# A change to a kernel

A Trainium2 kernel in raw Bass. Each change is traced through the code before it is run; then its result is given, and at the end why.

## The inputs

From the reference program:

~~~python
kernel_name = 'mk_flamingo_gated_d2_seqx_r8_2c9d9b'
~~~

The reference program's inputs, by name, type and shape:

~~~text
x: float32 [2, 512, 128]
ctx_768: float32 [2, 32, 96]
g_xattn: float32 [2]
g_ffn: float32 [2]
L0_xattn_ln1_g: float32 [128]
L0_xattn_ln1_b: float32 [128]
L0_xattn_ln2_g: float32 [96]
L0_xattn_ln2_b: float32 [96]
L0_xattn_Wq: float32 [128, 128]
L0_xattn_bq: float32 [128]
L0_xattn_Wk: float32 [96, 128]
L0_xattn_bk: float32 [128]
L0_xattn_Wv: float32 [96, 128]
L0_xattn_bv: float32 [128]
L0_xattn_Wo: float32 [128, 128]
L0_xattn_bo: float32 [128]
L0_ffn_router_w: float32 [8, 128]
L0_ffn_w1: float32 [8, 128, 128]
L0_ffn_w2: float32 [8, 128, 128]
L1_xattn_Wq: float32 [128, 512]
L1_xattn_Wk: float32 [96, 512]
L1_xattn_Wv: float32 [96, 512]
L1_xattn_Wo: float32 [512, 128]
L1_xattn_bo: float32 [128]
L1_ffn_w_gate: float32 [128, 8]
L1_ffn_b_gate: float32 [8]
L1_ffn_W1: float32 [8, 128, 512]
L1_ffn_b1: float32 [8, 512]
L1_ffn_W2: float32 [8, 512, 128]
L1_ffn_b2: float32 [8, 128]
~~~

## The kernel

This version passes the check below. Parts that the changes do not touch are left out, as marked.

~~~python
import concourse.bass as bass
from concourse import mybir
from contextlib import ExitStack
P = 128
EPS = 1e-05
HALF_RANGE = 2048
ALU = mybir.AluOpType
ACT = mybir.ActivationFunctionType
AX = mybir.AxisListType
F32 = mybir.dt.float32
F16 = mybir.dt.float16
I32 = mybir.dt.int32
# ... lines 13 to 17 left out
def offsets(table):
    at, out = 0, {}
# ... lines 20 to 23 left out
def gated_blocks_kernel(nc, A, out):
    B, N, D = A["x"].shape
    NC, DC = 32, 96
    K = N // P
    T = B * K
    J = B * NC
    X = 8
    H1, HD = 8, 64
    C1 = H1 * HD // P
    F1 = 512
    M1 = F1 // P
    TS = T + X - 1
    S = TS * P
# ... lines 37 to 40 left out
    SC0, SC1 = float(D) ** -0.5, float(HD) ** -0.5
    assert S <= HALF_RANGE
    with ExitStack() as ctx:
        def sb(name, shape, dt=F32):
            return ctx.enter_context(nc.sbuf_tensor(name, shape, dt))
        bank = [ctx.enter_context(nc.psum_tensor(f"bank{i}", [P, 512], F32)) for i in range(8)]
# ... lines 47 to 50 left out
        def E(name, rows=P):
            a, b = eo[name]
            return early[0:rows, a:b]
        def Lt(name, rows=P):
            a, b = lo_[name]
# ... lines 56 to 62 stand in the diff
        st = sb("stats", [P, T, 6])
        mv = sb("mean_var", [P, T, 2])
        va = sb("var_eps", [P, T])
# ... lines 66 to 74 stand in the diff
        cva = sb("ctx_var_eps", [J, 1])
        crs = sb("ctx_rstd", [J, 1])
        c2T = sb("ctx_normT", [DC, J])
# ... lines 78 to 99 stand in the diff
        pr = sb("probs", [P, 2, 512])
        pTh = sb("probsT_hi", [P, 2, 512], F16)
        pTl = sb("probsT_lo", [P, 2, 512], F16)
        mx = sb("row_max", [P, 2, 16])
        sm = sb("row_sum", [P, 2, 16])
        ri = sb("row_inv", [P, 2, 16])
        w0 = sb("w0", [P, 2, X * P])
        w0h = sb("w0_hi", [P, 2, X * P], F16)
        w0l = sb("w0_lo", [P, 2, X * P], F16)
        w1 = sb("w1", [P, 2, X * F1])
        w1h = sb("w1_hi", [P, 2, X * F1], F16)
        w1l = sb("w1_lo", [P, 2, X * F1], F16)
# ... lines 112 to 118 left out
        yg = sb("expert_out", [P, 2, 512])
        lg = sb("logits", [P, T, X])
# ... lines 121 to 126 left out
        gt = sb("expert_gate", [P, T, X])
        zs = sb("denom", [P, T])
# ... lines 129 to 136 left out
        base = sb("base", [P, X])
# ... lines 138 to 145 left out
        iotas = sb("slot_row", [P, S], F16)
        slotc = sb("slot_col", [P, TS])
        zh = sb("z_hi", [P, T, D], F16)
# ... lines 149 to 153 left out
        made = {}
        def s(name):
            if name not in made:
                made[name] = ctx.enter_context(nc.semaphore(name))
            return made[name]
        block = ctx.enter_context(nc.Block())
        def tok(a, b):
            return a[b].rearrange("(p k) d -> p k d", k=K)
        def half(t, b):
            return t[:, b * K:(b + 1) * K]
# ... lines 164 to 170 stand in the diff
        def on_pool(g, k):
            return k in ((), (), (1, 3, 5, 7), (1, 3, 5, 6, 7), range(T))[g]
# ... lines 173 to 177 left out
        def gather_onehot(eng, g, k):
            a, b = slots(g)
            return eng.tensor_scalar(G[:, k, a:b], iotas[:, a:b], pos[:, k:k + 1], None, ALU.is_equal)
# ... lines 181 to 186 stand in the diff
            sp.dma_start(half(x, 0), tok(A["x"], 0)).then_inc(s("x_in0"), 16)
            sp.dma_start(early[:, eo["wk0"][0]:], A["early"][:, eo["wk0"][0]:]).then_inc(s("weights0_in"), 16)
            sp.dma_start(half(x, 1), tok(A["x"], 1)).then_inc(s("x_in1"), 16)
            sp.dma_start(w0[:, :, :], A["w0"]).then_inc(s("w0_in"), 16)
            sp.dma_start(lay1[:, :, :], A["attn1"]).then_inc(s("attn1_in"), 16)
            sp.dma_start(late[:, :], A["late"]).then_inc(s("late_in"), 16)
            for i in range(2):
                sp.dma_start(w1[:, i, :], A["w1"][:, i, :]).then_inc(s(f"w1_in{i}"), 16)
            sp.dma_start(b12f[:, :], A["b12"]).then_inc(s("b12_in"), 16)
            for b in range(B):
                sp.wait_ge(s("x4"), b + 1)
                sp.dma_start(tok(out, b), half(x, b)).then_inc(s("stored"), 16)
            sp.wait_ge(s("stored"), 16 * B)
# ... lines 200 to 252 stand in the diff
            pool.wait_ge(s("pos"), 1)
            pool.wait_ge(s("w1_lo"), W1S)
# ... lines 255 to 259 left out
        def _(act):
            a = nc.scalar
            act.wait_ge(s("early_in"), 16)
            a.activation(tg[:, :], E("gates"), ACT.Tanh).then_inc(s("tanh"), 1)
# ... lines 264 to 322 stand in the diff
                act.wait_ge(s("gather_ps"), g + 1)
                if g >= 2:
                    act.wait_ge(s("h1_ps"), GROUPS[g - 2][1])
                a.copy(zsh[:, g % 2, 0:b0 - a0], bank[4 + g % 2][:, 0:b0 - a0]).then_inc(s("sorted_hi"), 1)
            sorted_hi(0)
            sorted_hi(1)
            for b in range(B):
                act.wait_ge(s("pos_ps"), b + 1)
                a.copy(posr[:, b * N:(b + 1) * N], bank[b][:, :]).then_inc(s("pos_row"), 1)
            def y1_hi(t):
# ... lines 333 to 335 left out
                a.copy(yhl[:, t % 2, 0, :], y1b[t % 2][:, 0:D]).then_inc(s("y1_hi"), 1)
# ... lines 337 to 347 left out
        def _(pe):
            mm, tr = nc.tensor.matmul, nc.tensor.transpose
            def mm3(out_ap, sh, sl, mh, ml, start=True, stop=True):
                mm(out_ap, sh, mh, start=start, stop=False, skip_group_check=True)
                mm(out_ap, sh, ml, start=False, stop=False, skip_group_check=True)
                return mm(out_ap, sl, mh, start=False, stop=stop, skip_group_check=True)
            pe.wait_ge(s("early_in"), 16)
            pe.wait_ge(s("cz"), 1)
            tr(bank[6][0:DC, 0:J], cz[:, :], ident[0:J, 0:J]).then_inc(s("ctx_tr"), 1)
# ... lines 357 to 359 left out
            mm(bank[7][:, J:2 * J], E("wv0", DC), c2T[:, :], start=True, stop=True).then_inc(s("kv0_ps"), 1)
            def transpose_z(i, b):
                pe.wait_ge(s("z"), i * B + b + 1)
# ... lines 363 to 388 stand in the diff
            for c in range(C1):
                last = mm(bank[4][:, 256 + c * J:256 + (c + 1) * J], lay1[0:DC, 2, c * P:(c + 1) * P], E("ctxT", DC), start=True, stop=True)
            last.then_inc(s("kv1_ps"), 1)
# ... lines 392 to 398 stand in the diff
            pe.wait_ge(s("kv1"), 1)
            for c in range(C1):
                last = mm(bank[5][:, c * P:(c + 1) * P], lay1[:, 0, c * P:(c + 1) * P], kb1[:, c], start=True, stop=True)
            last.then_inc(s("kq1_ps"), 1)
            for b in range(B):
# ... lines 404 to 487 stand in the diff
            for k in range(T):
                n = T - k
# ... lines 490 to 517 left out
            def up1(t):
# ... lines 519 to 524 left out
                for c in range(M1):
                    at = bass.ds(e * F1 + c * P, P)
# ... lines 527 to 531 left out
            def down1(t, e):
# ... lines 533 to 535 left out
                for c in range(M1):
                    at = bass.ds(e * F1 + c * P, P)
# ... lines 538 to 564 left out
        def _(dve):
            v = nc.vector
            step = [0]
            def link(ins):
                step[0] += 1
                ins.then_inc(s("dve_step"), 1)
                dve.wait_ge(s("dve_step"), step[0])
            def stats(i, b):
                for k in range(K):
                    last = v.bn_stats(st[:, b * K + k, :], x[:, b * K + k, :])
                link(last)
                for k in range(K):
                    last = v.bn_aggr(mv[:, b * K + k, :], st[:, b * K + k, :])
                link(last)
                if i == 0:
                    v.tensor_scalar(half(va, b), mv[:, b * K:(b + 1) * K, 1], 1.0 + EPS, EPS * EPS, ALU.mult, ALU.add).then_inc(s("var"), 1)
                else:
                    v.tensor_scalar(half(va, b), mv[:, b * K:(b + 1) * K, 1], EPS, None, ALU.add).then_inc(s("var"), 1)
            def apply(i, b):
                dve.wait_ge(s("rstd"), i * B + b + 1)
                for k in range(K):
                    t = b * K + k
                    last = v.tensor_scalar(z[:, t, :], x[:, t, :], mv[:, t, 0:1], rs[:, t:t + 1], ALU.subtract, ALU.mult)
                last.then_inc(s("z"), 1)
            def zT_lo(i, b):
                dve.wait_ge(s("zT_hi"), i * B + b + 1)
                v.tensor_tensor(zTl[:, b, :], bank[b][:, :], zTh[:, b, :], ALU.subtract).then_inc(s("zT_lo"), 1)
            def split(hi, lo, src):
                link(v.tensor_copy(hi, src))
                return v.tensor_tensor(lo, src, hi, ALU.subtract)
# ... lines 595 to 597 left out
            v.tensor_scalar(cva[:, :], cmv[:, 1:2], EPS, None, ALU.add).then_inc(s("cvar"), 1)
            dve.wait_ge(s("crstd"), 1)
            v.tensor_scalar(cz[:, :], E("ctx", J), cmv[:, 0:1], crs[:, 0:1], ALU.subtract, ALU.mult).then_inc(s("cz"), 1)
            dve.wait_ge(s("x_in0"), 16)
            stats(0, 0)
# ... lines 603 to 683 stand in the diff
                    link(v.tensor_tensor(half(lg, b), ps, Lt("b_gate").unsqueeze(1).to_broadcast(full), ALU.add))
                for k in range(K):
                    last = v.max(m8[:, b * K + k, :], lg[:, b * K + k, :])
                link(last)
                shift = lambda: v.tensor_tensor(half(ls, b), half(lg, b), bc(m8[:, b * K:(b + 1) * K, 0], full), ALU.subtract).then_inc(s("lshift"), 1)
                if i == 0:
                    shift()
                for k in range(K):
                    last = v.max_index(i8[:, b * K + k, :], m8[:, b * K + k, :], lg[:, b * K + k, :])
                link(last)
                which = Lt("iota8").unsqueeze(1).to_broadcast(full)
                if i == 1:
                    v.tensor_tensor(half(oh16, b), which, bc(i8[:, b * K:(b + 1) * K, 0], full), ALU.is_equal).then_inc(s("chosen"), 1)
                    shift()
                last = v.tensor_tensor(half(oh, b), which, bc(i8[:, b * K:(b + 1) * K, 0], full), ALU.is_equal)
                if i == 0:
                    link(v.tensor_tensor(half(oh2, b), which, bc(i8[:, b * K:(b + 1) * K, 1], full), ALU.is_equal))
                    link(v.tensor_tensor(half(oh, b), half(oh, b), half(oh2, b), ALU.add))
            def gate_values(i, b):
                full = [P, K, X]
                dve.wait_ge(s("lexp"), i * B + b + 1)
                link(v.tensor_reduce(half(zs, b), half(ex, b), AX.X, ALU.add))
                link(v.reciprocal(half(zs, b), half(zs, b)))
# ... lines 707 to 713 stand in the diff
                dve.wait_ge(s("h_hi"), u + 1)
                v.scalar_tensor_tensor(hl[:, u % 2, :], bank[2 + u % 2][:, :], 0.0, hh[:, u % 2, :], ALU.max, ALU.subtract).then_inc(s("h_lo"), 1)
# ... lines 716 to 745 stand in the diff
                if u == X + 3:
# ... lines 747 to 787 stand in the diff
            rank = bank[7][:, 128:128 + (T + 1) * X].rearrange("p (t e) -> p t e", e=X)
            link(v.tensor_tensor(cmp[:, :, :], bc(rank[:, T, :], [P, X, 8]), Lt("thresholds").rearrange("p (e j) -> p e j", e=X), ALU.is_gt))
# ... lines 790 to 794 left out
            v.tensor_reduce(pos[:, :], pt8[:, :, :], AX.X, ALU.add).then_inc(s("pos"), 1)
            dve.wait_ge(s("pos"), 1)
            dve.wait_ge(s("iotas"), 1)
# ... lines 798 to 801 left out
            dve.wait_ge(s("w1_lo"), W1S)
# ... lines 803 to 813 left out
            def sorted_lo(g):
                a0, b0 = slots(g)
                dve.wait_ge(s("sorted_hi"), g + 1)
                v.tensor_tensor(zsl[:, g % 2, 0:b0 - a0], bank[4 + g % 2][:, 0:b0 - a0], zsh[:, g % 2, 0:b0 - a0], ALU.subtract).then_inc(s("sorted_lo"), 1)
            def return_onehot(t):
                if t >= 2:
                    dve.wait_ge(s("returned"), t - 1)
                v.tensor_scalar(Q[:, t % 2, :], posr[:, :], slotc[:, t:t + 1], None, ALU.is_equal).then_inc(s("return_onehot"), 1)
# ... lines 822 to 843 left out
            dve.wait_ge(s("returned"), TS)
# ... lines 845 to 849 left out
def kernel(**inputs):
# ... lines 851 to 855 left out
    X, M = 8, 4
    def table(columns, parts):
        at, width = offsets(columns)
        out = np.zeros((P, width), np.float32)
        for name, part in parts.items():
            lo, hi = at[name]
# ... lines 862 to 864 left out
    def rows(v, n=P):
        return np.broadcast_to(v.reshape(1, -1), (n, v.size))
# ... lines 867 to 872 left out
    sent = {
        "x": a["x"],
        "early": table(EARLY, {
            "ident": np.eye(P, dtype=np.float32), "ctx": ctx, "ctxT": ctx.T,
# ... lines 877 to 883 stand in the diff
            "before": p[:, None] < p[None, :], "iota8": rows(np.arange(X)),
            "before8": rows(P * (np.arange(X)[None, :] < np.arange(X)[:, None])),
# ... lines 886 to 911 left out
~~~

## The check

Each version is built for the chip and then run in the instruction-level simulator with its race detector on. The run must end, and the outputs must be finite and agree with the reference within bounds. A version can fail by a data race, a semaphore race, a deadlock, NaN or inf, wrong values, a read of memory that it has not written, or a refusal by the build. The simulator fills memory that was never written with NaN and refuses most reads of bytes that still belong to an earlier tile.

## Change 1, to the kernel above

~~~diff
--- before.py
+++ after.py
@@ -56,7 +56,6 @@
             return late[0:rows, a:b]
         ident = E("ident")
         x = sb("x_res", [P, T, D])
-        xb = sb("x_plus_bias", [P, T, D])
         z = sb("z", [P, T, D])
         zTh = sb("zT_hi", [P, B, N], F16)
         zTl = sb("zT_lo", [P, B, N], F16)
@@ -66,9 +65,9 @@
         rs = sb("rstd", [P, T])
         nhalf = sb("minus_half", [P, T])
         mask4g = sb("mask4g", [P, 4])
-        onesf = sb("ones_row", [1, P], F16)
+        ones_row = sb("ones_row", [1, P], F16)
+        ones_row32 = sb("ones_row32", [1, P])
         tg = sb("tanh_gates", [P, 4])
-        bog = sb("bias_gated", [P, 2, D])
         cz = sb("ctx_norm", [J, DC])
         cst = sb("ctx_stats", [J, 6])
         cmv = sb("ctx_mean_var", [J, 2])
@@ -78,22 +77,17 @@
         kT0 = sb("kT0", [P, J])
         vT0 = sb("vT0", [P, B, 4, NC])
         kq0 = sb("kq0", [D, J])
-        kq0g = sb("kq0g", [D, J])
         kq0h = sb("kq0_hi", [D, J], F16)
         kq0l = sb("kq0_lo", [D, J], F16)
-        c0f = sb("score_bias", [1, J])
         c0h = sb("score_bias_hi", [1, B, 4, NC], F16)
         c0l = sb("score_bias_lo", [1, B, 4, NC], F16)
-        vo0 = sb("vo0", [P, B, 4, D])
         vo0h = sb("vo0_hi", [P, B, 4, D], F16)
         vo0l = sb("vo0_lo", [P, B, 4, D], F16)
         lay1 = sb("attn1_weights", [P, 4, 512])
         kb1 = sb("k_blocks", [P, C1, 2, J])
         vb1 = sb("v_blocks", [P, C1, B, 2, NC])
-        kq1 = sb("kq1", [D, B, H1 * NC])
         kq1h = sb("kq1_hi", [D, B, H1 * NC], F16)
         kq1l = sb("kq1_lo", [D, B, H1 * NC], F16)
-        vo1 = sb("vo1", [P, B, 2, D])
         vo1h = sb("vo1_hi", [P, B, 2, D], F16)
         vo1l = sb("vo1_lo", [P, B, 2, D], F16)
         sd = sb("scores_shifted", [P, 2, 512])
@@ -164,7 +158,7 @@
         def bc(a, shape):
             return a.unsqueeze(len(a.shape)).to_broadcast(shape)
         UW = X * P // 2
-        W1S = 8
+        W1S = 16
         w0f, w0hf, w0lf = (t[:, :, :].rearrange("p a n -> p (a n)") for t in (w0, w0h, w0l))
         w1f, w1hf, w1lf = (t[:, :, :].rearrange("p a n -> p (a n)") for t in (w1, w1h, w1l))
         W1W = 2 * X * F1 // W1S
@@ -181,6 +175,17 @@
         def onehots_made(pool_side, g, k):
             return sum(on_pool(i, j) == pool_side for i in range(g + 1) for j in range(T) if (i, j) <= (g, k))
         h1b, y1b = (bank[2], bank[6]), (bank[3], bank[7])
+        W1EARLY = 6
+        def gated_on_act(u):
+            return u >= X - 1 or u % 2 == 1
+        def gated_count(u):
+            return sum(gated_on_act(i) == gated_on_act(u) for i in range(u + 1))
+        score_bank = (bank[6], bank[6], bank[3], bank[2])
+        probs_bank = (bank[7], bank[7], bank[4], bank[5])
+        out_bank = (bank[0], bank[2], bank[6], bank[7])
+        logit_bank = {(1, 0): bank[6], (1, 1): bank[7], (3, 0): bank[3], (3, 1): bank[2]}
+        def out1_ps(q):
+            return out_bank[q][:, 0:2 * D]
         @block.sync
         def _(sp):
             sp.dma_start(early[:, 0:eo["wk0"][0]], A["early"][:, 0:eo["wk0"][0]]).then_inc(s("early_in"), 16)
@@ -200,53 +205,54 @@
         @block.gpsimd
         def _(pool):
             pool.memset(nhalf[:, :], -0.5).then_inc(s("nhalf"), 1)
-            pool.memset(onesf[:, :], 1.0)
+            pool.memset(ones_row[:, :], 1.0)
+            pool.memset(ones_row32[:, :], 1.0)
             pool.memset(ones16[:, :], 1.0).then_inc(s("ones"), 1)
             pool.wait_ge(s("nhalf"), 1)
             pool.wait_ge(s("cvar"), 1)
             pool.tensor_tensor(crs[:, :], cva[:, :], nhalf[0:J, 0:1], ALU.pow).then_inc(s("crstd"), 1)
+            def slot_numbers(i):
+                w = S // 4
+                return pool.iota(iotas[:, i * w:(i + 1) * w], [[1, w]], base=i * w, channel_multiplier=0, allow_small_or_imprecise_dtypes=True)
             def rstd(i, b):
                 pool.wait_ge(s("var"), i * B + b + 1)
                 pool.tensor_tensor(half(rs, b), half(va, b), half(nhalf, b), ALU.pow).then_inc(s("rstd"), 1)
-            def add_bias(i, b):
-                if i == 0:
-                    pool.wait_ge(s("bias_gated"), 1)
-                pool.tensor_tensor(half(xb, b), half(x, b), bog[:, i].unsqueeze(1).to_broadcast([P, K, D]), ALU.add).then_inc(s("xb"), 1)
             def low_part(dst, src, hi, a, n):
                 return pool.tensor_tensor(dst[:, a:a + n], src[:, a:a + n], hi[:, a:a + n], ALU.subtract)
+            def w1_lo(i):
+                pool.wait_ge(s("w1_hi"), i + 1)
+                low_part(w1lf, w1f, w1hf, i * W1W, W1W).then_inc(s("w1_lo"), 1)
+            slot_numbers(0)
             rstd(0, 0)
+            slot_numbers(1)
+            slot_numbers(2)
             rstd(0, 1)
-            add_bias(0, 0)
-            add_bias(0, 1)
+            slot_numbers(3)
+            pool.iota(slotc[:, :], [[P, TS]], base=0, channel_multiplier=1, allow_small_or_imprecise_dtypes=True).then_inc(s("iotas"), 1)
             for i in range(4):
                 pool.wait_ge(s("w0_hi"), i + 1)
                 low_part(w0lf, w0f, w0hf, i * UW, UW).then_inc(s("w0_lo"), 1)
-            pool.iota(iotas[:, :], [[1, S]], base=0, channel_multiplier=0, allow_small_or_imprecise_dtypes=True)
-            pool.iota(slotc[:, :], [[P, TS]], base=0, channel_multiplier=1, allow_small_or_imprecise_dtypes=True).then_inc(s("iotas"), 1)
             rstd(1, 0)
             rstd(1, 1)
+            for i in range(W1EARLY):
+                w1_lo(i)
             def collect(u):
                 b = u // X
-                pool.wait_ge(s("y_gated"), u + 1)
+                pool.wait_ge(s("y_gated_act" if gated_on_act(u) else "y_gated_dve"), gated_count(u))
                 if u:
                     pool.wait_ge(s("x2"), u)
                 pool.tensor_tensor(half(x, b), half(x, b), yg[:, u % 2, :].rearrange("p (k d) -> p k d", k=K), ALU.add).then_inc(s("x2"), 1)
-            for u in range(X):
-                collect(u)
-            for u in range(X, 2 * X):
+            for u in range(2 * X):
                 collect(u)
                 if u == X + 2:
                     rstd(2, 0)
-                    add_bias(1, 0)
+            w1_lo(W1EARLY)
             rstd(2, 1)
-            add_bias(1, 1)
-            for i in range(W1S):
-                pool.wait_ge(s("w1_hi"), i + 1)
-                low_part(w1lf, w1f, w1hf, i * W1W, W1W).then_inc(s("w1_lo"), 1)
-                if i == 3:
+            for i in range(W1EARLY + 1, W1S):
+                w1_lo(i)
+                if i == W1EARLY + 3:
                     rstd(3, 0)
-                if i == 5:
-                    rstd(3, 1)
+            rstd(3, 1)
             for b in range(B):
                 pool.wait_ge(s("z_hi"), b + 1)
                 pool.tensor_tensor(half(zl, b), half(z, b), half(zh, b), ALU.subtract).then_inc(s("z_lo"), 1)
@@ -264,59 +270,123 @@
             def zT_hi(i, b):
                 act.wait_ge(s("zT_ps"), i * B + b + 1)
                 a.copy(zTh[:, b, :], bank[b][:, :]).then_inc(s("zT_hi"), 1)
-            zT_hi(0, 0)
-            zT_hi(0, 1)
-            act.wait_ge(s("w0_in"), 16)
-            for i in range(4):
+            def hi(dst, src, **kw):
+                return a.activation(dst, src, ACT.Copy, **kw)
+            def w0_hi(i):
+                if i == 0:
+                    act.wait_ge(s("w0_in"), 16)
                 a.copy(w0hf[:, i * UW:(i + 1) * UW], w0f[:, i * UW:(i + 1) * UW]).then_inc(s("w0_hi"), 1)
-                if i < 2:
-                    act.wait_ge(s("shift0"), i + 1)
-                    a.activation(pr[:, i, 0:P], sd[:, i, 0:P], ACT.Exp, scale=SC0).then_inc(s("exp0"), 1)
-            for b in range(B):
+            def w1_hi(i):
+                if i % (W1S // 2) == 0:
+                    act.wait_ge(s(f"w1_in{i // (W1S // 2)}"), 16)
+                a.copy(w1hf[:, i * W1W:(i + 1) * W1W], w1f[:, i * W1W:(i + 1) * W1W]).then_inc(s("w1_hi"), 1)
+            def exp0(b):
+                act.wait_ge(s("shift0"), b + 1)
+                a.activation(pr[:, b, 0:P], sd[:, b, 0:P], ACT.Exp, scale=SC0).then_inc(s("exp0"), 1)
+            def probs0_hi(b):
                 act.wait_ge(s("pT0_ps"), b + 1)
                 a.copy(pTh[:, b, 0:P], bank[2 + b][:, P:2 * P]).then_inc(s("pT0_hi"), 1)
-            zT_hi(1, 0)
             def lexp(i, b):
                 act.wait_ge(s("lshift"), i * B + b + 1)
                 a.activation(half(ex, b), half(ls, b), ACT.Exp).then_inc(s("lexp"), 1)
+            zT_hi(0, 0)
+            act.wait_ge(s("kq0_ps"), 1)
+            a.copy(kq0[:, :], bank[5][:, 0:J]).then_inc(s("kq0"), 1)
+            act.wait_ge(s("c0_ps"), 1)
+            a.copy(c0h[:, :, :, :], bank[7][0:1, 256:256 + J].rearrange("p (b j) -> p b j", b=B).unsqueeze(2).to_broadcast([1, B, 4, NC])).then_inc(s("c0_hi"), 1)
+            act.wait_ge(s("mask_gated"), 1)
+            act.wait_ge(s("vo0_ps"), 1)
+            for k in range(K):
+                last = a.activation(vo0h[:, :, k, :], bank[6][:, 0:B * D].rearrange("p (b d) -> p b d", b=B), ACT.Copy, scale=mask4g[:, k:k + 1])
+            last.then_inc(s("vo0_hi"), 1)
+            zT_hi(0, 1)
+            w0_hi(0)
+            exp0(0)
+            w0_hi(1)
+            exp0(1)
+            w0_hi(2)
+            probs0_hi(0)
+            w0_hi(3)
+            probs0_hi(1)
+            act.wait_ge(s("kv1_ps"), 1)
+            for hd in range(2):
+                a.activation(kb1[:, :, hd, :], bank[4][:, 0:256].rearrange("p (c j) -> p c j", c=C1), ACT.Copy, scale=E("mask2")[:, hd:hd + 1])
+            for hd in range(2):
+                last = a.activation(vb1[:, :, :, hd, :], bank[4][:, 256:512].rearrange("p (c b j) -> p c b j", c=C1, b=B), ACT.Copy, scale=E("mask2")[:, hd:hd + 1])
+            last.then_inc(s("kv1"), 1)
+            w1_hi(0)
+            act.wait_ge(s("kq1_ps"), 1)
+            a.copy(kq1h[:, :, :].rearrange("p b (h j) -> p h b j", h=H1), bank[5][:, :].rearrange("p (h b j) -> p h b j", h=H1, b=B)).then_inc(s("kq1_hi"), 1)
+            act.wait_ge(s("vo1_ps"), 1)
+            a.activation(vo1h[:, :, :, :].rearrange("p b g d -> p (b g d)"), bank[4][:, :], ACT.Copy, scale=tg[:, 1:2]).then_inc(s("vo1_hi"), 1)
+            w1_hi(1)
+            zT_hi(1, 0)
+            w1_hi(2)
+            w1_hi(3)
+            w1_hi(4)
+            w1_hi(5)
             lexp(0, 0)
             def hidden0(u):
                 act.wait_ge(s("h_ps"), u + 1)
                 if u >= 2:
                     act.wait_ge(s("y_ps"), u - 1)
                 a.activation(hh[:, u % 2, :], bank[2 + u % 2][:, :], ACT.Relu).then_inc(s("h_hi"), 1)
-            done = [0]
-            def w1_hi():
-                i = done[0]
-                done[0] += 1
-                if i % 4 == 0:
-                    act.wait_ge(s(f"w1_in{i // 4}"), 16)
-                a.copy(w1hf[:, i * W1W:(i + 1) * W1W], w1f[:, i * W1W:(i + 1) * W1W]).then_inc(s("w1_hi"), 1)
-            for u in range(2 * X):
-                hidden0(u)
-                if u == 1:
-                    zT_hi(1, 1)
-                if u == 3:
-                    lexp(0, 1)
-                if u in (4, 6, 8, 14):
-                    w1_hi()
-                if u == X + 4:
-                    zT_hi(2, 0)
-            for q in range(T // 2):
+            def gated(u):
+                e, b = u % X, u // X
+                act.wait_ge(s("y_ps"), u + 1)
+                if u >= 2:
+                    act.wait_ge(s("x2"), u - 1)
+                act.wait_ge(s("gates_made"), b + 1)
+                for k in range(K):
+                    last = a.activation(yg[:, u % 2, k * D:(k + 1) * D], bank[4 + u % 2][:, k * D:(k + 1) * D], ACT.Copy, scale=gt[:, b * K + k, e:e + 1])
+                last.then_inc(s("y_gated_act"), 1)
+            def exp1(q):
                 act.wait_ge(s("shift1"), q + 1)
                 a.activation(pr[:, q % 2, :], sd[:, q % 2, :], ACT.Exp, scale=SC1).then_inc(s("exp1"), 1)
-                if q == 0:
-                    zT_hi(2, 1)
-                w1_hi()
+            def probs1_hi(q):
                 act.wait_ge(s("pT1_ps"), q + 1)
                 if q >= 2:
                     act.wait_ge(s("o1_ps"), q - 1)
-                a.copy(pTh[:, q % 2, :], bank[4 + q % 2][:, :]).then_inc(s("pT1_hi"), 1)
-            for b in range(B):
-                zT_hi(3, b)
-            for b in range(B):
+                a.copy(pTh[:, q % 2, :], probs_bank[q][:, :]).then_inc(s("pT1_hi"), 1)
+            def z_hi(b):
                 a.copy(half(zh, b), half(z, b)).then_inc(s("z_hi"), 1)
+            hidden0(0)
+            for u in range(2 * X):
+                if u + 1 < 2 * X:
+                    hidden0(u + 1)
+                if gated_on_act(u):
+                    gated(u)
+                if u == 2:
+                    zT_hi(1, 1)
+                if u == 5:
+                    lexp(0, 1)
+                if u in (3, 4):
+                    w1_hi(3 + u)
+                if u == X + 4:
+                    zT_hi(2, 0)
+                if u == X + 6:
+                    exp1(0)
+            w1_hi(8)
+            probs1_hi(0)
+            exp1(1)
+            w1_hi(9)
+            w1_hi(10)
+            probs1_hi(1)
+            w1_hi(11)
+            zT_hi(2, 1)
+            w1_hi(12)
+            w1_hi(13)
+            exp1(2)
+            w1_hi(14)
+            probs1_hi(2)
+            exp1(3)
+            zT_hi(3, 0)
+            w1_hi(15)
+            probs1_hi(3)
+            z_hi(0)
             lexp(1, 0)
+            zT_hi(3, 1)
+            z_hi(1)
             lexp(1, 1)
             def sorted_hi(g):
                 a0, b0 = slots(g)
@@ -363,26 +433,30 @@
                 for k in range(K):
                     last = tr(bank[b][:, k * P:(k + 1) * P], z[:, b * K + k, :], ident[:, :])
                 last.then_inc(s("zT_ps"), 1)
+            def scores0(b):
+                pe.wait_ge(s("zT_lo"), b + 1)
+                pe.wait_ge(s("kq0_lo"), 1)
+                for k in range(K):
+                    mm3(bank[2 + b][:, k * NC:(k + 1) * NC], zTh[:, b, k * P:(k + 1) * P], zTl[:, b, k * P:(k + 1) * P],
+                        kq0h[:, b * NC:(b + 1) * NC], kq0l[:, b * NC:(b + 1) * NC], start=k == 0, stop=False)
+                pe.wait_ge(s("c0_lo"), 1)
+                mm(bank[2 + b][:, 0:P], ones_row[:, :], c0h[0:1, b], start=False, stop=False, skip_group_check=True)
+                mm(bank[2 + b][:, 0:P], ones_row[:, :], c0l[0:1, b], start=False, stop=True, skip_group_check=True).then_inc(s("s0_ps"), 1)
             transpose_z(0, 0)
             pe.wait_ge(s("kv0"), 1)
             mm(bank[5][:, 0:J], E("wq0T"), kT0[:, :], start=True, stop=True).then_inc(s("kq0_ps"), 1)
+            pe.wait_ge(s("ones"), 1)
             for b in range(B):
-                last = mm(bank[6][:, b * D:(b + 1) * D], vT0[:, b], E("wo0"), start=True, stop=True)
+                mm(bank[6][:, b * D:(b + 1) * D], vT0[:, b], E("wo0"), start=True, stop=False, skip_group_check=True)
+                last = mm(bank[6][:, b * D:(b + 1) * D], ones_row32[:, :], E("bo0", 1), start=False, stop=True, skip_group_check=True)
             last.then_inc(s("vo0_ps"), 1)
-            transpose_z(0, 1)
             pe.wait_ge(s("kq0"), 1)
             vec = E("vecs")
             mm(bank[7][0:1, 256:256 + J], vec[:, 1:2], kq0[:, :], start=True, stop=False)
             mm(bank[7][0:1, 256:256 + J], vec[:, 2:3], kT0[:, :], start=False, stop=True).then_inc(s("c0_ps"), 1)
-            pe.wait_ge(s("c0"), 1)
-            for b in range(B):
-                pe.wait_ge(s("zT_lo"), b + 1)
-                mm(bank[2 + b][:, 0:P], onesf[:, :], c0h[0:1, b], start=True, stop=True, skip_group_check=True)
-                mm(bank[2 + b][:, 0:P], onesf[:, :], c0l[0:1, b], start=False, stop=True, skip_group_check=True)
-                for k in range(K):
-                    last = mm3(bank[2 + b][:, k * NC:(k + 1) * NC], zTh[:, b, k * P:(k + 1) * P], zTl[:, b, k * P:(k + 1) * P],
-                               kq0h[:, b * NC:(b + 1) * NC], kq0l[:, b * NC:(b + 1) * NC], start=False)
-                last.then_inc(s("s0_ps"), 1)
+            scores0(0)
+            transpose_z(0, 1)
+            scores0(1)
             pe.wait_ge(s("attn1_in"), 16)
             for c in range(C1):
                 mm(bank[4][:, c * J:(c + 1) * J], lay1[0:DC, 1, c * P:(c + 1) * P], E("ctxT", DC), start=True, stop=True)
@@ -392,7 +466,7 @@
             for b in range(B):
                 pe.wait_ge(s("p0"), b + 1)
                 tr(bank[2 + b][:, P:2 * P], pr[:, b, 0:P], ident[:, :]).then_inc(s("pT0_ps"), 1)
-            pe.wait_ge(s("vo0"), 1)
+            pe.wait_ge(s("vo0_lo"), 1)
             for b in range(B):
                 pe.wait_ge(s("pT0_lo"), b + 1)
                 mm3(bank[b][:, :], pTh[:, b, 0:P], pTl[:, b, 0:P], vo0h[:, b], vo0l[:, b]).then_inc(s("o0_ps"), 1)
@@ -404,84 +478,97 @@
                 for c in range(C1):
                     r = 64 * (c % 2)
                     at = (b * 2 + c // 2) * D
-                    last = mm(bank[4][r:r + 64, at:at + D], vb1[:, c, b], lay1[:, 3, c * P:(c + 1) * P], start=True, stop=True)
+                    last = mm(bank[4][r:r + 64, at:at + D], vb1[:, c, b], lay1[:, 3, c * P:(c + 1) * P], start=True, stop=c > 0, skip_group_check=True)
+                    if c == 0:
+                        mm(bank[4][0:NC, at:at + D], ones_row32[:, 0:NC], E("bo1", 1), start=False, stop=True, skip_group_check=True)
             last.then_inc(s("vo1_ps"), 1)
             def logits(i, b):
                 pe.wait_ge(s("zT_lo"), i * B + b + 1)
                 pe.wait_ge(s("router"), 1)
                 for k in range(K):
                     at = (b * K + k) * X
-                    last = mm3(bank[6 + b][:, at:at + X], zTh[:, b, k * P:(k + 1) * P], zTl[:, b, k * P:(k + 1) * P],
+                    last = mm3(logit_bank[i, b][:, at:at + X], zTh[:, b, k * P:(k + 1) * P], zTl[:, b, k * P:(k + 1) * P],
                                rth[:, i // 2 * X:(i // 2 + 1) * X], rtl[:, i // 2 * X:(i // 2 + 1) * X])
                 last.then_inc(s("lg_ps"), 1)
             transpose_z(1, 0)
-            pe.wait_ge(s("vo1"), 1)
             logits(1, 0)
             pe.wait_ge(s("w0_lo"), 4)
+            pe.wait_ge(s("kq1_lo"), 1)
+            pe.wait_ge(s("vo1_lo"), 1)
             def up0(u):
                 e, b = u % X, u // X
                 if u >= 2:
                     pe.wait_ge(s("h_lo"), u - 1)
                 mm3(bank[2 + u % 2][:, :], w0h[:, 0, e * P:(e + 1) * P], w0l[:, 0, e * P:(e + 1) * P], zTh[:, b, :], zTl[:, b, :]).then_inc(s("h_ps"), 1)
+            def y_taken(u):
+                pe.wait_ge(s("y_gated_act" if gated_on_act(u) else "y_gated_dve"), gated_count(u))
             def down0(u):
                 e, b = u % X, u // X
                 pe.wait_ge(s("h_lo"), u + 1)
                 if u >= 2:
-                    pe.wait_ge(s("y_gated"), u - 1)
+                    y_taken(u - 2)
                 for k in range(K):
                     last = mm3(bank[4 + u % 2][:, k * D:(k + 1) * D], hh[:, u % 2, k * P:(k + 1) * P], hl[:, u % 2, k * P:(k + 1) * P],
                                w0h[:, 1, e * P:(e + 1) * P], w0l[:, 1, e * P:(e + 1) * P])
                 last.then_inc(s("y_ps"), 1)
+            def scores1(q):
+                b = q // 2
+                if q == 1:
+                    pe.wait_ge(s("shift1"), 1)
+                if q == 3:
+                    pe.wait_ge(s("x3"), 2)
+                pe.wait_ge(s("zT_lo"), 2 * B + b + 1)
+                for v in range(2):
+                    k = (q % 2) * 2 + v
+                    last = mm3(score_bank[q][:, v * 256:(v + 1) * 256], zTh[:, b, k * P:(k + 1) * P], zTl[:, b, k * P:(k + 1) * P], kq1h[:, b], kq1l[:, b])
+                last.then_inc(s("s1_ps"), 1)
+            def turn1(q):
+                pe.wait_ge(s("p1"), q + 1)
+                if q == 1:
+                    pe.wait_ge(s("pT1_lo"), 1)
+                for v in range(4):
+                    last = tr(probs_bank[q][:, v * P:(v + 1) * P], pr[:, q % 2, v * P:(v + 1) * P], ident[:, :])
+                last.then_inc(s("pT1_ps"), 1)
+            def mix1(q):
+                b = q // 2
+                pe.wait_ge(s("pT1_lo"), q + 1)
+                for v in range(2):
+                    for g in range(2):
+                        c = (v * 2 + g) * P
+                        last = mm3(out1_ps(q)[:, v * D:(v + 1) * D], pTh[:, q % 2, c:c + P], pTl[:, q % 2, c:c + P],
+                                   vo1h[:, b, g, :], vo1l[:, b, g, :], start=g == 0, stop=g == 1)
+                last.then_inc(s("o1_ps"), 1)
             up0(0)
             for u in range(2 * X):
                 if u + 1 < 2 * X:
                     up0(u + 1)
+                if u == X + 6:
+                    scores1(0)
                 down0(u)
-                if u == 0:
+                if u == 2:
                     transpose_z(1, 1)
-                if u == 1:
+                if u == 4:
                     logits(1, 1)
-                if u == X + 3:
+                if u == X + 4:
                     transpose_z(2, 0)
-            def scores1(q):
-                b = q // 2
-                if q >= 2:
-                    pe.wait_ge(s("shift1"), q - 1)
-                pe.wait_ge(s("zT_lo"), 2 * B + b + 1)
-                for v in range(2):
-                    k = (q % 2) * 2 + v
-                    last = mm3(bank[2 + q % 2][:, v * 256:(v + 1) * 256], zTh[:, b, k * P:(k + 1) * P], zTl[:, b, k * P:(k + 1) * P], kq1h[:, b], kq1l[:, b])
-                last.then_inc(s("s1_ps"), 1)
-            def turn1(q):
-                pe.wait_ge(s("p1"), q + 1)
-                for v in range(4):
-                    last = tr(bank[4 + q % 2][:, v * P:(v + 1) * P], pr[:, q % 2, v * P:(v + 1) * P], ident[:, :])
-                last.then_inc(s("pT1_ps"), 1)
-            def mix1(q):
-                b = q // 2
-                pe.wait_ge(s("pT1_lo"), q + 1)
-                if q >= 2:
-                    pe.wait_ge(s("x3"), q - 1)
-                for v in range(2):
-                    for g in range(2):
-                        c = (v * 2 + g) * P
-                        last = mm3(bank[6 + q % 2][:, v * D:(v + 1) * D], pTh[:, q % 2, c:c + P], pTl[:, q % 2, c:c + P],
-                                   vo1h[:, b, g, :], vo1l[:, b, g, :], start=g == 0, stop=g == 1)
-                last.then_inc(s("o1_ps"), 1)
-            pe.wait_ge(s("y_gated"), 2 * X)
-            scores1(0)
             scores1(1)
             turn1(0)
+            mix1(0)
+            turn1(1)
+            mix1(1)
+            y_taken(2 * X - 2)
+            y_taken(2 * X - 1)
             transpose_z(2, 1)
-            for q in range(T // 2):
-                if q + 2 < T // 2:
-                    scores1(q + 2)
-                if q + 1 < T // 2:
-                    turn1(q + 1)
-                mix1(q)
-            for b in range(B):
-                transpose_z(3, b)
-                logits(3, b)
+            scores1(2)
+            scores1(3)
+            turn1(2)
+            transpose_z(3, 0)
+            mix1(2)
+            logits(3, 0)
+            turn1(3)
+            mix1(3)
+            transpose_z(3, 1)
+            logits(3, 1)
             rank = bank[7][:, 128:128 + (T + 1) * X]
             pe.wait_ge(s("chosen"), B)
             mm(rank[:, 0:T * X], before16[:, :], oh16[:, :, :], start=True, stop=True, skip_group_check=True)
@@ -603,81 +690,74 @@
             vec = E("vecs")
             dve.wait_ge(s("ctx_tr"), 1)
             v.tensor_scalar(c2T[:, :], bank[6][0:DC, 0:J], vec[0:DC, 5:6], vec[0:DC, 6:7], ALU.mult, ALU.add).then_inc(s("ctx_T"), 1)
+            dve.wait_ge(s("tanh"), 1)
+            v.tensor_scalar(mask4g[:, :], E("mask4"), tg[:, 0:1], None, ALU.mult).then_inc(s("mask_gated"), 1)
             apply(0, 0)
-            dve.wait_ge(s("x_in1"), 16)
-            stats(0, 1)
             dve.wait_ge(s("kv0_ps"), 1)
             v.tensor_scalar(kT0[:, :], bank[7][:, 0:J], vec[:, 3:4], None, ALU.add)
             v.tensor_scalar(vT0[:, :, :, :], bank[7][:, J:2 * J].rearrange("p (b j) -> p b j", b=B).unsqueeze(2).to_broadcast([P, B, 4, NC]),
                             vec[:, 4:5], None, ALU.add).then_inc(s("kv0"), 1)
+            dve.wait_ge(s("x_in1"), 16)
+            stats(0, 1)
+            dve.wait_ge(s("kq0_ps"), 1)
+            dve.wait_ge(s("kq0"), 1)
+            link(v.tensor_scalar(kq0h[:, :], bank[5][:, 0:J], vec[:, 0:1], None, ALU.mult))
+            v.scalar_tensor_tensor(kq0l[:, :], bank[5][:, 0:J], vec[:, 0:1], kq0h[:, :], ALU.mult, ALU.subtract).then_inc(s("kq0_lo"), 1)
+            zT_lo(0, 0)
+            dve.wait_ge(s("c0_hi"), 1)
+            v.tensor_tensor(c0l[:, :, :, :], bank[7][0:1, 256:256 + J].rearrange("p (b j) -> p b j", b=B).unsqueeze(2).to_broadcast([1, B, 4, NC]),
+                            c0h[:, :, :, :], ALU.subtract).then_inc(s("c0_lo"), 1)
             apply(0, 1)
-            dve.wait_ge(s("kq0_ps"), 1)
-            v.tensor_copy(kq0[:, :], bank[5][:, 0:J]).then_inc(s("kq0"), 1)
-            link(v.tensor_scalar(kq0g[:, :], bank[5][:, 0:J], vec[:, 0:1], None, ALU.mult))
-            link(split(kq0h[:, :], kq0l[:, :], kq0g[:, :]))
-            dve.wait_ge(s("tanh"), 1)
-            link(v.tensor_scalar(mask4g[:, :], E("mask4"), tg[:, 0:1], None, ALU.mult))
-            dve.wait_ge(s("c0_ps"), 1)
-            link(v.tensor_copy(c0f[:, :], bank[7][0:1, 256:256 + J]))
-            c0b = c0f[:, :].rearrange("p (b j) -> p b j", b=B).unsqueeze(2).to_broadcast([1, B, 4, NC])
-            split(c0h[:, :, :, :], c0l[:, :, :, :], c0b).then_inc(s("c0"), 1)
-            for b in range(B):
-                zT_lo(0, b)
-            dve.wait_ge(s("vo0_ps"), 1)
-            for b in range(B):
-                v.tensor_tensor(vo0[:, b], bank[6][:, b * D:(b + 1) * D].unsqueeze(1).to_broadcast([P, 4, D]),
-                                bc(mask4g[:, :], [P, 4, D]), ALU.mult)
-            for i in range(2):
-                last = v.tensor_scalar(bog[:, i], E(f"bo{i}"), tg[:, i:i + 1], None, ALU.mult)
-            last.then_inc(s("bias_gated"), 1)
-            def softmax(Sc, q, Gr, w, shift, expd, done, count, between=None):
-                sq, pq = (t[:, q, 0:Gr * w].rearrange("p (g w) -> p g w", g=Gr) for t in (sd, pr))
-                m, u, r = mx[:, q, 0:Gr], sm[:, q, 0:Gr], ri[:, q, 0:Gr]
-                link(v.tensor_reduce(m, Sc, AX.X, ALU.max))
-                v.tensor_tensor(sq, Sc, bc(m, [P, Gr, w]), ALU.subtract).then_inc(s(shift), 1)
-                if between:
-                    between()
+            def softmax_shift(Sc, q, Gr, w, shift):
+                sq = sd[:, q, 0:Gr * w].rearrange("p (g w) -> p g w", g=Gr)
+                link(v.tensor_reduce(mx[:, q, 0:Gr], Sc, AX.X, ALU.max))
+                v.tensor_tensor(sq, Sc, bc(mx[:, q, 0:Gr], [P, Gr, w]), ALU.subtract).then_inc(s(shift), 1)
+            def softmax_divide(q, Gr, w, expd, made, count):
+                pq = pr[:, q, 0:Gr * w].rearrange("p (g w) -> p g w", g=Gr)
                 dve.wait_ge(s(expd), count)
-                link(v.tensor_reduce(u, pq, AX.X, ALU.add))
-                link(v.reciprocal(r, u))
-                v.tensor_tensor(pq, pq, bc(r, [P, Gr, w]), ALU.mult).then_inc(s(done), 1)
-            def split_vo0(b):
-                split(vo0h[:, b], vo0l[:, b], vo0[:, b]).then_inc(s("vo0"), 1)
-            for b in range(B):
+                link(v.tensor_reduce(sm[:, q, 0:Gr], pq, AX.X, ALU.add))
+                link(v.reciprocal(ri[:, q, 0:Gr], sm[:, q, 0:Gr]))
+                v.tensor_tensor(pq, pq, bc(ri[:, q, 0:Gr], [P, Gr, w]), ALU.mult).then_inc(s(made), 1)
+            def shift0(b):
                 dve.wait_ge(s("s0_ps"), b + 1)
-                softmax(bank[2 + b][:, 0:P].rearrange("p (k j) -> p k j", k=K), b, K, NC, "shift0", "exp0", "p0", b + 1,
-                        lambda: link(split(vo0h[:, b], vo0l[:, b], vo0[:, b])))
-            v.tensor_copy(mask4g[:, 0:1], mask4g[:, 0:1]).then_inc(s("vo0"), 1)
-            dve.wait_ge(s("kv1_ps"), 1)
-            for hd in range(2):
-                v.tensor_scalar(kb1[:, :, hd, :], bank[4][:, 0:256].rearrange("p (c j) -> p c j", c=C1), E("mask2")[:, hd:hd + 1], None, ALU.mult)
-            for hd in range(2):
-                last = v.tensor_scalar(vb1[:, :, :, hd, :], bank[4][:, 256:512].rearrange("p (c b j) -> p c b j", c=C1, b=B), E("mask2")[:, hd:hd + 1], None, ALU.mult)
-            last.then_inc(s("kv1"), 1)
-            for b in range(B):
+                softmax_shift(bank[2 + b][:, 0:P].rearrange("p (k j) -> p k j", k=K), b, K, NC, "shift0")
+            def probs0_lo(b):
                 dve.wait_ge(s("pT0_hi"), b + 1)
                 v.tensor_tensor(pTl[:, b, 0:P], bank[2 + b][:, P:2 * P], pTh[:, b, 0:P], ALU.subtract).then_inc(s("pT0_lo"), 1)
             def first_out(b):
                 dve.wait_ge(s("o0_ps"), b + 1)
-                dve.wait_ge(s("xb"), b + 1)
-                link(v.tensor_tensor(half(x, b), bank[b][:, :].rearrange("p (k d) -> p k d", k=K), half(xb, b), ALU.add))
-                stats(1, b)
+                link(v.tensor_tensor(half(x, b), bank[b][:, :].rearrange("p (k d) -> p k d", k=K), half(x, b), ALU.add))
+            shift0(0)
+            dve.wait_ge(s("vo0_hi"), 1)
+            for k in range(K):
+                last = v.scalar_tensor_tensor(vo0l[:, :, k, :], bank[6][:, 0:B * D].rearrange("p (b d) -> p b d", b=B), mask4g[:, k:k + 1],
+                                              vo0h[:, :, k, :], ALU.mult, ALU.subtract)
+            last.then_inc(s("vo0_lo"), 1)
+            softmax_divide(0, K, NC, "exp0", "p0", 1)
+            zT_lo(0, 1)
+            shift0(1)
+            probs0_lo(0)
+            softmax_divide(1, K, NC, "exp0", "p0", 2)
             first_out(0)
+            stats(1, 0)
+            probs0_lo(1)
             dve.wait_ge(s("late_in"), 16)
             split(rth[:, :], rtl[:, :], late[:, 0:2 * X]).then_inc(s("router"), 1)
+            apply(1, 0)
             first_out(1)
-            apply(1, 0)
-            dve.wait_ge(s("kq1_ps"), 1)
-            for b in range(B):
-                v.tensor_copy(kq1[:, b].rearrange("p (h j) -> p h j", h=H1), bank[5][:, :].rearrange("p (h b j) -> p h b j", h=H1, b=B)[:, :, b, :])
-            dve.wait_ge(s("vo1_ps"), 1)
-            v.tensor_scalar(vo1[:, :, :, :].rearrange("p b g d -> p (b g d)"), bank[4][:, :], tg[:, 1:2], None, ALU.mult).then_inc(s("vo1"), 1)
+            stats(1, 1)
             zT_lo(1, 0)
+            dve.wait_ge(s("kq1_hi"), 1)
+            v.tensor_tensor(kq1l[:, :, :].rearrange("p b (h j) -> p h b j", h=H1), bank[5][:, :].rearrange("p (h b j) -> p h b j", h=H1, b=B),
+                            kq1h[:, :, :].rearrange("p b (h j) -> p h b j", h=H1), ALU.subtract).then_inc(s("kq1_lo"), 1)
+            dve.wait_ge(s("vo1_hi"), 1)
+            v.scalar_tensor_tensor(vo1l[:, :, :, :].rearrange("p b g d -> p (b g d)"), bank[4][:, :], tg[:, 1:2],
+                                   vo1h[:, :, :, :].rearrange("p b g d -> p (b g d)"), ALU.mult, ALU.subtract).then_inc(s("vo1_lo"), 1)
             apply(1, 1)
             def gate(i, b, kind):
                 full = [P, K, X]
                 dve.wait_ge(s("lg_ps"), i * B + b + 1)
-                ps = bank[6 + b][:, b * K * X:(b + 1) * K * X].rearrange("p (t e) -> p t e", t=K)
+                ps = logit_bank[2 * i + 1, b][:, b * K * X:(b + 1) * K * X].rearrange("p (t e) -> p t e", t=K)
                 if i == 0:
                     link(v.tensor_copy(half(lg, b), ps))
                 else:
@@ -707,7 +787,7 @@
                 link(v.tensor_scalar(half(zs, b), half(zs, b), tg[:, 2 + i:3 + i], None, ALU.mult))
                 if i == 0:
                     link(v.tensor_tensor(half(gt, b), half(ex, b), half(oh, b), ALU.mult))
-                    link(v.tensor_tensor(half(gt, b), half(gt, b), bc(half(zs, b), full), ALU.mult))
+                    v.tensor_tensor(half(gt, b), half(gt, b), bc(half(zs, b), full), ALU.mult).then_inc(s("gates_made"), 1)
             gate(0, 0, 0)
             gate_values(0, 0)
             def lo0(u):
@@ -716,30 +796,43 @@
             def gated(u):
                 e, b = u % X, u // X
                 dve.wait_ge(s("y_ps"), u + 1)
+                dve.wait_ge(s("gates_made"), b + 1)
                 if u >= 2:
                     dve.wait_ge(s("x2"), u - 1)
                 v.tensor_tensor(yg[:, u % 2, :].rearrange("p (k d) -> p k d", k=K), bank[4 + u % 2][:, :].rearrange("p (k d) -> p k d", k=K),
-                                bc(gt[:, b * K:(b + 1) * K, e], [P, K, D]), ALU.mult).then_inc(s("y_gated"), 1)
+                                bc(gt[:, b * K:(b + 1) * K, e], [P, K, D]), ALU.mult).then_inc(s("y_gated_dve"), 1)
+            def shift1(q):
+                dve.wait_ge(s("s1_ps"), q + 1)
+                if q >= 2:
+                    dve.wait_ge(s("exp1"), q - 1)
+                softmax_shift(score_bank[q][:, :].rearrange("p (g j) -> p g j", j=NC), q % 2, 16, NC, "shift1")
+            def divide1(q):
+                softmax_divide(q % 2, 16, NC, "exp1", "p1", q + 1)
+            def probs1_lo(q):
+                dve.wait_ge(s("pT1_hi"), q + 1)
+                v.tensor_tensor(pTl[:, q % 2, :], probs_bank[q][:, :], pTh[:, q % 2, :], ALU.subtract).then_inc(s("pT1_lo"), 1)
+            def out1(q):
+                dve.wait_ge(s("o1_ps"), q + 1)
+                v.tensor_tensor(x[:, 2 * q:2 * q + 2, :], out1_ps(q).rearrange("p (u d) -> p u d", u=2),
+                                x[:, 2 * q:2 * q + 2, :], ALU.add).then_inc(s("x3"), 1)
             lo0(0)
             for u in range(2 * X):
                 if u + 1 < 2 * X:
                     lo0(u + 1)
-                if u == 1:
+                if not gated_on_act(u):
+                    gated(u)
+                if u == 2:
                     zT_lo(1, 1)
-                if u == 2:
+                if u == 4:
                     gate(0, 1, 0)
+                if u == 5:
                     gate_values(0, 1)
-                if u == 4:
-                    link(split(kq1h[:, :, :], kq1l[:, :, :], kq1[:, :, :]))
-                if u == 5:
-                    link(split(vo1h[:, :, :, :], vo1l[:, :, :, :], vo1[:, :, :, :]))
                 if u == 6:
                     v.tensor_copy(before16[:, :], Lt("before"))
                     v.tensor_copy(ident16[:, :], ident)
                     dve.wait_ge(s("b12_in"), 16)
                     link(v.tensor_copy(b12s[:, :], b12f[:, :]))
                     v.tensor_tensor(b12s[32:BR, :], b12f[32:BR, :], b12s[32:BR, :], ALU.subtract)
-                gated(u)
                 if u == X + 1:
                     dve.wait_ge(s("x2"), X)
                     stats(2, 0)
@@ -747,41 +840,35 @@
                     apply(2, 0)
                 if u == X + 4:
                     zT_lo(2, 0)
+                if u == X + 6:
+                    shift1(0)
+            divide1(0)
             dve.wait_ge(s("x2"), 2 * X)
             stats(2, 1)
-            def lo1(q):
-                dve.wait_ge(s("pT1_hi"), q + 1)
-                v.tensor_tensor(pTl[:, q % 2, :], bank[4 + q % 2][:, :], pTh[:, q % 2, :], ALU.subtract).then_inc(s("pT1_lo"), 1)
-            def out1(q):
-                dve.wait_ge(s("o1_ps"), q + 1)
-                dve.wait_ge(s("xb"), B + q // 2 + 1)
-                v.tensor_tensor(x[:, 2 * q:2 * q + 2, :], bank[6 + q % 2][:, 0:2 * D].rearrange("p (u d) -> p u d", u=2),
-                                xb[:, 2 * q:2 * q + 2, :], ALU.add).then_inc(s("x3"), 1)
-            for q in range(T // 2):
-                dve.wait_ge(s("s1_ps"), q + 1)
-                if q >= 2:
-                    dve.wait_ge(s("pT1_ps"), q - 1)
-                    out1(q - 2)
-                def between():
-                    if q == 0:
-                        apply(2, 1)
-                    if q == 1:
-                        zT_lo(2, 1)
-                    if q:
-                        lo1(q - 1)
-                    if q == 3:
-                        dve.wait_ge(s("x3"), 2)
-                        stats(3, 0)
-                softmax(bank[2 + q % 2][:, :].rearrange("p (g j) -> p g j", j=NC), q % 2, 16, NC, "shift1", "exp1", "p1", q + 1, between)
-            out1(T // 2 - 2)
-            lo1(T // 2 - 1)
+            shift1(1)
+            probs1_lo(0)
+            apply(2, 1)
+            divide1(1)
+            zT_lo(2, 1)
+            out1(0)
+            probs1_lo(1)
+            shift1(2)
+            out1(1)
+            dve.wait_ge(s("x3"), 2)
+            stats(3, 0)
+            divide1(2)
+            shift1(3)
             apply(3, 0)
-            out1(T // 2 - 1)
+            probs1_lo(2)
+            divide1(3)
+            zT_lo(3, 0)
+            out1(2)
+            probs1_lo(3)
+            gate(1, 0, 1)
+            out1(3)
             dve.wait_ge(s("x3"), T // 2)
             stats(3, 1)
-            zT_lo(3, 0)
             apply(3, 1)
-            gate(1, 0, 1)
             zT_lo(3, 1)
             gate(1, 1, 1)
             dve.wait_ge(s("rank_ps"), 1)
@@ -877,7 +964,7 @@
             "gates": rows(np.concatenate([a["g_xattn"], a["g_ffn"]])), "vecs": vecs,
             "mask4": p[:, None] // 32 == np.arange(4), "mask2": p[:, None] // 64 == np.arange(2),
             "wk0": a["L0_xattn_Wk"], "wv0": a["L0_xattn_Wv"], "wq0T": a["L0_xattn_Wq"].T, "wo0": a["L0_xattn_Wo"],
-            "bo0": rows(a["L0_xattn_bo"]), "bo1": rows(a["L1_xattn_bo"]),
+            "bo0": rows(a["L0_xattn_bo"], 1), "bo1": rows(a["L1_xattn_bo"], 1),
         }),
         "late": table(LATE, {
             "routerT": a["L0_ffn_router_w"].T, "w_gate": a["L1_ffn_w_gate"], "b_gate": rows(a["L1_ffn_b_gate"]),
~~~

### Trace

1. Hunks in order.
   - Allocations: `xb`, `bog`, `kq0g`, `c0f`, `vo0`, `kq1`, `vo1` leave; `onesf` is renamed `ones_row`, and `ones_row32` comes.
   - `W1S` 8 to 16; new `score_bank`, `probs_bank`, `out_bank`, `logit_bank`, `gated_on_act`.
   - Pool: iotas split in four, `add_bias` gone, `w1_lo` split around the collects, `y_gated` becomes two semaphores.
   - ACT: takes high parts of kq0, c0, vo0, kq1, vo1, the k/v blocks and some `gated`; its tail is reordered.
   - PE: `scores0` with c0 added last, bias matmuls into banks 6 and 4, attention 1 reordered over banks 0, 2 to 7.
   - DVE: low parts read from PSUM, softmax cut into shift and divide, tail reordered.
   - Host: `bo0`, `bo1` sent as one row.

2. Layer-0 prologue. Is bank 5 read by ACT and DVE at once? ACT copies kq0 and increments `kq0`; DVE has `dve.wait_ge(s("kq0"), 1)` before its two reads. Bank 7: PE waits `kv0` and `kq0` before writing c0, ACT increments `c0_hi`, DVE waits it. Bank 6: DVE's `vo0_lo` reads follow `vo0_hi`. These accesses are separated by completion semaphores.

3. Bias by matmul. `ones_row32` [1,128] is written by Pool before `ones`, which PE waits for. For bank 6, b=1's `start=True` clears the bank's bits after b=0's pair is complete; the PSUM page says the data stays, so b=0 survives. In bank 4, c=0 writes rows 0:64 with start, then the bias adds to rows 0:32 before c=2 clears quadrants 0 and 1. Each softmax group sums to 1 and only head 0 carries bo1, so the bias enters once. The values hold.

4. Layer-0 order. ACT runs exp0(0), exp0(1), probs0_hi(0), probs0_hi(1). DVE runs shift0(0), vo0_lo, divide(0), zT_lo(0,1), shift0(1), probs0_lo(0), divide(1), first_out(0). `zT_lo(0,1)` needs `zT_hi` 2, which needs transpose_z(0,1), issued by PE after scores0(0) with no later DVE need. first_out(0) needs `o0_ps` 1, which needs `p0` 2, `vo0_lo`, `pT0_lo` 1, all earlier on DVE. No cycle here.

5. Split gating. `gated_on_act`: u=1,3,5 and 7 to 15 on ACT, u=0,2,4,6 on DVE. collect(0) waits DVE count 1; collect(1) ACT count 1; collect(8) ACT count 5 (1,3,5,7,8); collect(15) count 12. Slot reuse: gated(u) waits `x2` u-1, so collect(u-2) is done. PE's down0(u) waits `y_taken(u - 2)`. ACT reads gt after `gates_made` b+1.

6. Loop order by hand.
   - u=0: ACT has already passed lexp(0,0); DVE does gated(0).
   - u=2: PE down0(2), transpose_z(1,1); ACT zT_hi(1,1) after hidden0(3); DVE zT_lo(1,1).
   - u=4: PE logits(1,1) into bank 7; DVE gate(0,1).
   - u=5: ACT lexp(0,1) after gated(5), which needs only `gates_made` 1; DVE gate_values(0,1).
   - u=14: PE scores1(0) waits `zT_lo` 5, set at u=12; DVE shift1(0), ACT exp1(0).
   - u=15: down0(15), gated(15), collect(15) give `x2` 16.
   The loop drains.

7. W1 pieces: W1W = 2·8·512/16 = 512, so pieces 0 to 7 lie in w1[:,0] and 8 to 15 in w1[:,1]; `i % (W1S // 2) == 0` waits w1_in0 and w1_in1 at 0 and 8. Pool's w1_lo(0..5) need ACT's w1_hi(0..5), which precede hidden0(0). Counts close.

8. Attention 1 queue order, the most rearranged part. PE after the loop: scores1(1), turn1(0), mix1(0), turn1(1), mix1(1), y_taken(14), y_taken(15), transpose_z(2,1). DVE after the loop: divide1(0), stats(2,1), shift1(1), probs1_lo(0), apply(2,1), divide1(1), zT_lo(2,1), out1(0), probs1_lo(1). ACT: w1_hi(8), probs1_hi(0), exp1(1), w1_hi(9), w1_hi(10), probs1_hi(1), w1_hi(11), zT_hi(2,1).

   q=0: scores1(1) waits `shift1` 1, met at u=14. turn1(0) waits `p1` 1 from divide1(0). probs1_hi(0) follows, then probs1_lo(0) gives `pT1_lo` 1. mix1(0) passes. exp1(1) follows shift1(1), so divide1(1) passes and gives `p1` 2. turn1(1) passes with `pT1_lo` 1, so `pT1_ps` = 2 and ACT does probs1_hi(1), `pT1_hi` = 2.

9. Next, does mix1(1) get its input? Its first instruction is `pe.wait_ge(s("pT1_lo"), q + 1)`, so `pT1_lo` >= 2. The only increment of `pT1_lo` is in `probs1_lo`, whose q=1 call stands after `zT_lo(2, 1)` on DVE. That call begins `dve.wait_ge(s("zT_hi"), i * B + b + 1)`, which is 2·2+1+1 = 6.

   `zT_hi` has been raised by (0,0), (0,1), (1,0), (1,1), (2,0): 5. The sixth is ACT's zT_hi(2,1), which waits `zT_ps` 6. PE has issued transposes (0,0), (0,1), (1,0), (1,1), (2,0): 5. The sixth is transpose_z(2,1), which PE issues only after mix1(1).

   So PE at mix1(1) waits DVE's probs1_lo(1); DVE at zT_lo(2,1) waits ACT's zT_hi(2,1); ACT waits PE's transpose_z(2,1), behind mix1(1). Three queues close a ring. Each wait stands in its queue ahead of the instruction the next one needs, so no timing opens it.

10. Could another increment break the ring? `zT_ps` is raised only in `transpose_z`, `zT_hi` only in ACT's `zT_hi`. Pool gives no way out: rstd(2,1) comes after w1_lo(6) and has already served apply(2,1).

11. Remaining places, briefly. scores1(1) reuses bank 6 after `shift1` 1; turn1(1) reuses bank 7 after `pT1_lo` 1; mix1(0) uses bank 0 after `zT_lo` 5; mix1(1) uses bank 2 after `h_lo` 15. scores1(3) waits `x3` 2 for bank 2. turn1(2) and turn1(3) reuse banks 4 and 5 after the two `y_taken`. ACT's Copy with a [P,1] scale fits the ScalarE page's pointer operand, and every new DVE op has one PSUM tensor input. The lines left out after the routing are not judged. Nothing met earlier than step 9 fails.

12. Weighing: the one fault found is the ring of step 9, certain on every schedule. No race, bad value or illegal operand appears before it in the printed lines. The forecast is that the run stops with PE at mix1(1), DVE at zT_lo(2,1) and ACT at zT_hi(2,1): a deadlock.

Verdict before the run: it deadlocks (chance of passing: 3 in 100).

### Result

The version deadlocked.

~~~text
DeadlockException: Deadlock detected!
simulate(): machine quiescent with 47 timeline(s) still parked — deadlock:
  core 0 I-1007: parked on SemWait { wait: SyncWait { sync_type: semaphore, id: 191, ant_name: Some("pT1_lo"), wait_mode: sem_ge_imm, wait_value: Some(2), wait_reg: None }, receive_overhead_ns: 29 }
  core 0 I-169: parked on SemWait { wait: SyncWait { sync_type: semaphore, id: 116, ant_name: Some("var"), wait_mode: sem_ge_imm, wait_value: Some(7), wait_reg: None }, receive_overhead_ns: 35 }
~~~

## Trying a fix

Step 9 found this ring. I-1007, parked on `pT1_lo` 2, is PE's mix1(1). I-169, parked on `var` 7, is Pool's rstd(3,0), a bystander behind stats(3,0). The repair must put probs1_lo(1) ahead of zT_lo(2,1) on DVE; PE and ACT keep their order.

~~~diff
--- before.py
+++ after.py
@@ -850,7 +850,7 @@
             apply(2, 1)
             divide1(1)
-            zT_lo(2, 1)
             out1(0)
             probs1_lo(1)
+            zT_lo(2, 1)
             shift1(2)
             out1(1)
~~~

out1(0) needs only mix1(0), and probs1_lo(1) needs ACT's probs1_hi(1), which precedes zT_hi(2,1). mix1(1) then passes, transpose_z(2,1) follows, and zT_lo(2,1) still precedes shift1(2), which needs scores1(2). The printed tail closes from there: scores1(3) gets `x3` 2, and transpose_z(3,0) gets z from apply(3,0). No count changes. The risk is a race or bad value in the tail, never reached before, or in left-out lines. Chance of passing: 85 in 100.

The patched version passed the check.

The run confirms that the ring is open, and the check found no second fault in the tail; the patched version was not run on a chip. The patch cures the fault. It gives up the early `zT_lo(2, 1)`, which now follows `out1(0)` and `probs1_lo(1)`. "The repair must" is too strong: by the code, `transpose_z(2, 1)` moved ahead of `mix1(1)` on PE would serve too.

## Why change 1 failed

The rule: a wait must not stand in its queue ahead of an instruction on which, through other queues, its own increment depends. It follows from queue order. Before the change, PE issued `transpose_z(2, 1)` right after `turn1(0)`, ahead of all the `mix1` calls, which protected these lines. The Trainium skill's hang guide lists unsatisfiable semaphore waits as a cause of kernel hangs, so a chip would hang too (not run).

The trace in hindsight. The forecast was right, and step 9 decided it. The printed `var` 7 fits step 10, where Pool gets past `rstd(2, 1)`.

Step 1 has one slip that does not touch the verdict: it gives ACT the high part of kq0, but ACT only makes the fp32 copy `kq0`, and DVE makes `kq0h`. The counts of steps 8 to 10, on which the verdict rests, hold on recount.

The bank-reuse and bias closures of steps 3 and 11 are not fully tested by a run that stops at the ring. The patched version shares that code except for the moved call, and it passed. Step 11 leaves the cut routing lines unjudged, and says so.

To carry over. When a change reorders per-engine call sequences by hand, list each engine's queue and, for each wait, find the increment that completes its count and follow the waits that stand ahead of that increment; where the chain comes back to the first wait, and no other increment can complete a count in it, it is a deadlock on every schedule.
